# Convolution, transformer attention and state-space network; attention phase is changed

A Trainium2 kernel in raw Bass, and a series of changes to it. Each change is traced through the code, then its result is given.

The attention phase runs one lead period and then 32 periods, one per image and group of four heads, each of 16 steps. The tensor engine writes row-maximum products and the "extra" units (Q, K and V projections, turned maxima, denominators) into the three slots of `ring`, each slot 512 fp32 wide, in an order fixed by `period_units` for all but the final denominators. The vector engine reduces the maximum units and counts them in `max_done`, while the scalar engine takes the extra units out and counts them in `extra_done`; `wait_for_bank` makes each unit of that order wait for the count of the slot's earlier unit. Bfloat16 copies `QH` and `KH`, counted by `cast_done`, feed the maximum products, which run ahead of the scores of the next group. The sync engine loads images and stores results, ordered by `extra_ready`, `od_free` and `att_stored`.

## The inputs

The reference program's inputs, by name, type and shape:

~~~text
x: float32 [16, 64, 32, 32]
L0_conv_w_qkv: float32 [768, 64]
L0_conv_w_proj: float32 [64, 256]
L0_conv_b_proj: float32 [64]
L0_conv_g1: float32 [64]
L0_conv_beta1: float32 [64]
L0_conv_g2: float32 [64]
L0_conv_beta2: float32 [64]
L0_conv_w1: float32 [256, 64]
L0_conv_b1: float32 [256]
L0_conv_w2: float32 [64, 256]
L0_conv_b2: float32 [64]
L1_conv_w1: float32 [64, 64, 3, 3]
L1_conv_g1: float32 [64]
L1_conv_b1: float32 [64]
L1_conv_m1: float32 [64]
L1_conv_v1: float32 [64]
L1_conv_w2: float32 [64, 64, 3, 3]
L1_conv_g2: float32 [64]
L1_conv_b2: float32 [64]
L1_conv_m2: float32 [64]
L1_conv_v2: float32 [64]
L2_conv_weight: float32 [1, 64, 1, 1]
L2_conv_bias: float32 [1, 64, 1, 1]
L3_conv_ln_w: float32 [64]
L3_conv_ln_b: float32 [64]
L3_conv_W_in: float32 [256, 64]
L3_conv_conv_w: float32 [128, 4]
L3_conv_conv_b: float32 [128]
L3_conv_W_x: float32 [36, 128]
L3_conv_W_dt: float32 [128, 4]
L3_conv_b_dt: float32 [128]
L3_conv_A_log: float32 [128, 16]
L3_conv_Dp: float32 [128]
L3_conv_W_out: float32 [64, 128]
~~~

## The kernel

This version passes the check below. Parts that the changes do not touch are left out, as marked.

~~~python
from contextlib import ExitStack
import concourse.bass as bass
from concourse import mybir
ALU = mybir.AluOpType
ACT = mybir.ActivationFunctionType
F32 = mybir.dt.float32
BF16 = mybir.dt.bfloat16
AX_X = mybir.AxisListType.X
P = 128
NB, C, IMG = 16, 64, 32
S = IMG * IMG
HALF = S // 2
PAIRS = NB // 2
EPS = 1e-5
DMA = 16
HEADS, DH = 8, 32
INNER = HEADS * DH
GH = P // DH
GROUPS = HEADS // GH
SCALE = float(DH) ** -0.5
KB = S // P
FLIGHT = 4
def for_both_images(vector):
    return vector.rearrange("(a c o) -> a c o", a=1, o=1).broadcast_to([2, C, 1])
def layer_norm_phase(nc, sem, x_d, gain, shift, mean_m, out_d):
    with ExitStack() as ctx:
        sb = lambda name, shape, dt=F32: ctx.enter_context(nc.sbuf_tensor(name, shape, dt))
# ... lines 28 to 35 left out
        stats = [ctx.enter_context(nc.psum_tensor(f"ln_stats{u}", [P, S], F32)) for u in range(FLIGHT)]
# ... lines 37 to 44 left out
        ROUNDS = PAIRS // FLIGHT
        @block.sync
        def _(sp):
            def load(i, u):
                sp.wait_ge(xc_done, FLIGHT * i + u + 1)
                sp.dma_start(x[:, u, :], xv[bass.ds(FLIGHT * i + u, 1)].rearrange("a p s -> (a p) s")).then_inc(x_in[u // 2], DMA)
# ... lines 51 to 117 left out
def attention_phase(nc, sem, xn_d, wqkvT, ident_bf, attn_d):
    NG = NB * GROUPS
    STEPS = 2 * KB
    LATE = 3
    SUMMED = 4
    SLOTS = 3
    extra = {0: [("q", 0), ("k", 0)], 1: [("q", 1), ("k", 1), ("den", 1)], 4: [("turn", 1)], 6: [("v", 0), ("v", 1)],
             9: [("den", 0)], 12: [("turn", 0)]}
    MADE_AHEAD = ("q", "k", "v")
    def max_quad(s):
        return (0, STEPS - LATE + s) if s < LATE else (1, s - LATE)
    def executed(stage, kind, which, s):
        ahead = kind in MADE_AHEAD or (kind == "turn" and which == 0) or (kind == "max" and s >= LATE)
        if stage == "lead":
            return ahead
        if stage == "last":
            return not ahead
        return not (stage == "first" and kind == "den" and which == 1)
    def period_units(stage):
        found, at = [], 0
        for s in range(STEPS):
            plan = [("max", h) for h in (0, 1)] + extra.get(s, []) + [("max", h) for h in (2, 3)]
            for kind, which in plan:
                if executed(stage, kind, which, s):
                    found.append((s, kind, which, at % SLOTS))
                at += 1
        return found
    UNITS = {stage: period_units(stage) for stage in ("lead", "first", "mid", "last")}
    N_MAX = {stage: sum(u[1] == "max" for u in us) for stage, us in UNITS.items()}
    N_EXTRA = {stage: len(us) - N_MAX[stage] for stage, us in UNITS.items()}
    def stage_before(stage, grp):
        if stage == "first":
            return "lead"
        return "first" if isinstance(grp, int) and grp == 1 else "mid"
    def counted_before(n, grp):
        if isinstance(grp, int) and grp <= 0:
            return n["lead"] * (grp + 1)
        return n["lead"] + n["first"] + n["mid"] * (grp - 1)
    def unit_count(stage, grp, unit):
        is_max = unit[1] == "max"
        same = [u for u in UNITS[stage] if (u[1] == "max") == is_max]
        return counted_before(N_MAX if is_max else N_EXTRA, grp) + same.index(unit) + 1
    def unit_of(stage, kind, which, s=None):
        return next(u for u in UNITS[stage] if u[1:3] == (kind, which) and s in (None, u[0]))
    def same_bank_before(stage, grp, unit):
        at = UNITS[stage].index(unit)
        for u in reversed(UNITS[stage][:at]):
            if u[3] == unit[3]:
                return stage, grp, u
        if stage == "lead":
            return None
        was = stage_before(stage, grp)
        return was, grp - 1, [u for u in UNITS[was] if u[3] == unit[3]][-1]
    with ExitStack() as ctx:
        sb = lambda name, shape, dt=F32: ctx.enter_context(nc.sbuf_tensor(name, shape, dt))
        ps = lambda name, shape: ctx.enter_context(nc.psum_tensor(name, shape, F32))
        xn = sb("at_xn", [P, S])
        w = sb("at_w", [P, 3 * INNER])
        ident = sb("at_ident", [P, P], BF16)
        ones = sb("at_ones", [P, P])
        ones_bf = sb("at_ones_bf", [P, P], BF16)
        QT = sb("at_QT", [P, 2, S])
        KT = sb("at_KT", [P, 2, S])
        QH = sb("at_QH", [P, 2, S], BF16)
        KH = sb("at_KH", [P, 2, S], BF16)
        V = sb("at_V", [P, 2, KB, P])
        probs = sb("at_probs", [P, KB, GH, HALF])
        prob_sums = sb("at_prob_sums", [P, 2, GH, HALF])
        pmax = sb("at_pmax", [P, 2, KB, GH])
        negm = sb("at_negm", [P, KB, GH, DH], BF16)
        nrow = sb("at_nrow", [P, 2, HALF], BF16)
        lden = sb("at_lden", [P, HALF])
        rden = sb("at_rden", [P, HALF])
        att = sb("at_att", [P, 2, HALF])
        sc = ps("at_sc", [P, GH, HALF])
        ring = ps("at_ring", [P, SLOTS, HALF])
        O = ps("at_O", [P, HALF])
        names = ("consts_in", "consts_set", "xn_in", "max_ready", "max_done", "extra_ready", "extra_done", "cast_done",
                 "negm_done", "sc_ready", "exp_done", "pv_done", "pool_sums", "lden_done", "rden_done", "od_free")
        (consts_in, consts_set, xn_in, max_ready, max_done, extra_ready, extra_done, cast_done, negm_done, sc_ready,
         exp_done, pv_done, pool_sums, lden_done, rden_done, od_free) = (sem(f"at_{n}") for n in names)
        att_stored = [sem(f"at_att_stored{n}") for n in range(2)]
        block = ctx.enter_context(nc.Block())
        def hs(h):
            return slice(h * HALF, (h + 1) * HALF)
        def blk(k):
            return slice(k * P, (k + 1) * P)
        def head(h):
            return slice(h * DH, (h + 1) * DH)
        def first_groups(grp):
            return isinstance(grp, int) and grp <= 0
        def image_loop(eng, period):
            period(0, 0, "first")
            period(1, 1, "mid")
            with eng.Fori(1, NB - 1) as i:
                for g in range(GROUPS):
                    period(GROUPS * i + g, g, "mid")
            period(NG - 2, 0, "mid")
            period(NG - 1, 1, "last")
        @block.sync
        def _(sp):
            for rows in (slice(0, C), slice(C, P)):
                sp.dma_start(w[rows, :], wqkvT).then_inc(consts_in, DMA)
            sp.dma_start(ident[:], ident_bf).then_inc(consts_in, DMA)
            def load_x(b):
                for rows in (slice(0, C), slice(C, P)):
                    sp.dma_start(xn[rows, :], xn_d[bass.ds(b, 1)].rearrange("a c s -> (a c) s")).then_inc(xn_in, DMA)
            def store(b, g, half):
                sp.wait_ge(od_free, 2 * (GROUPS * b + g) + half + 1)
                sp.dma_start(attn_d[bass.ds(b, 1), g * P:(g + 1) * P, hs(half)].rearrange("a c s -> (a c) s"),
                             att[:, half, :]).then_inc(att_stored[half], DMA)
            def image(b, stage):
                if stage != "first":
                    store(b - 1, 1, 1)
                if stage != "last":
                    at = "first" if stage == "first" else "mid"
                    sp.wait_ge(extra_ready, unit_count(at, GROUPS * b, unit_of(at, "v", 1)))
                    load_x(b + 1)
                store(b, 0, 0)
                store(b, 0, 1)
                store(b, 1, 0)
            load_x(0)
            image(0, "first")
            with sp.Fori(1, NB - 1) as i:
                image(i, "mid")
            image(NB - 1, "last")
            store(NB - 1, 1, 1)
            for half in range(2):
                sp.wait_ge(att_stored[half], NG * DMA)
        @block.tensor
        def _(pe):
            pe.wait_ge(consts_in, 3 * DMA)
            pe.wait_ge(consts_set, 3)
            def wait_for_bank(stage, grp, unit):
                before = same_bank_before(stage, grp, unit)
                if before:
                    pe.wait_ge(max_done if before[2][1] == "max" else extra_done, unit_count(*before))
            def maxima(stage, grp, par, s, heads):
                later, quad = max_quad(s)
                if not executed(stage, "max", heads[0], s):
                    return
                p = par if later == 0 else 1 - par
                if quad == 0 and heads[0] == 0:
                    pe.wait_ge(cast_done, 2 * (grp + later) + 2)
                for h in heads:
                    unit = unit_of(stage, "max", h, s)
                    wait_for_bank(stage, grp, unit)
                    nc.tensor.matmul(ring[:, unit[3], :], QH[head(h), p, blk(quad // 2)], KH[head(h), p, hs(quad % 2)],
                                     start=True, stop=True).then_inc(max_ready, 1)
            def project(stage, grp, par, half):
                if not executed(stage, "q", half, 0):
                    return
                if half == 0 and par == 1:
                    pe.wait_ge(xn_in, (grp + 3) * DMA)
                units = [unit_of(stage, kind, half) for kind in "qk"]
                for n, unit in enumerate(units):
                    wait_for_bank(stage, grp, unit)
                    rows = slice(n * C, (n + 1) * C)
                    at = n * INNER + (1 - par) * P
                    nc.tensor.matmul(ring[:, unit[3], :], w[rows, at:at + P], xn[rows, hs(half)],
                                     start=True, stop=True).then_inc(extra_ready, 1)
            def values_projected(stage, grp, par):
                if not executed(stage, "v", 0, 6):
                    return
                units = [unit_of(stage, "v", n) for n in range(2)]
                for unit in units:
                    wait_for_bank(stage, grp, unit)
                at = 2 * INNER + (1 - par) * P
                for k in range(KB):
                    n = k % 2
                    rows = slice(n * C, (n + 1) * C)
                    m = nc.tensor.matmul(ring[:, units[n][3], blk(k // 2)], xn[rows, blk(k)], w[rows, at:at + P],
                                         start=True, stop=True)
                    if k >= KB - 2:
                        m.then_inc(extra_ready, 1)
            def turn(stage, grp, half):
                if not executed(stage, "turn", half, 0):
                    return
                unit = unit_of(stage, "turn", half)
                wait_for_bank(stage, grp, unit)
                pe.wait_ge(negm_done, 2 * (grp + 1 - half) + half + 1)
                for k in range(KB // 2):
                    m = nc.tensor.matmul(ring[:, unit[3], blk(k)], negm[:, half * KB // 2 + k, :, :].rearrange("p h d -> p (h d)"),
                                         ident[:], start=True, stop=True)
                m.then_inc(extra_ready, 1)
            def denominators(stage, grp, half):
                if not executed(stage, "den", half, 0):
                    return
                unit = unit_of(stage, "den", half)
                wait_for_bank(stage, grp, unit)
                pe.wait_ge(pool_sums, SUMMED * (2 * (grp - half) + half + 1))
                srcs = [probs[:, k, :, :] for k in range(SUMMED + 1, KB)] + [prob_sums[:, half, :, :]]
                for n, src in enumerate(srcs):
                    for h in range(GH):
                        m = nc.tensor.matmul(ring[head(h), unit[3], :], ones[:, head(h)], src[:, h, :],
                                             start=(n == 0), stop=(n == len(srcs) - 1))
                m.then_inc(extra_ready, 1)
            def scores(stage, grp, par, s):
                half, kb = divmod(s, KB)
                if kb == 0:
                    at = stage if half else stage_before(stage, grp)
                    pe.wait_ge(extra_done, unit_count(at, grp if half else grp - 1, unit_of(at, "turn", half)))
                for h in range(GH):
                    if h % 2 == 0 and not (stage == "first" and s == 0):
                        pe.wait_ge(exp_done, 2 * (STEPS * grp + s - 1) + h // 2 + 1)
                    nc.tensor.matmul(sc[:, h, :], KT[head(h), par, blk(kb)], QT[head(h), par, hs(half)], start=True, stop=False)
                for h in range(GH):
                    row = slice(h * DH, h * DH + 1)
                    m = nc.tensor.matmul(sc[:, h, :], ones_bf[row, :], nrow[row, half, :], start=False, stop=True)
                    if h % 2:
                        m.then_inc(sc_ready, 1)
            def values(grp, par, s):
                half, kb = divmod(s, KB)
                if kb == 0 and not (isinstance(grp, int) and grp == 0 and half == 0):
                    pe.wait_ge(od_free, 2 * grp + half)
                for h in range(GH):
                    m = nc.tensor.matmul(O[head(h), :], V[:, par, kb, head(h)], probs[:, kb, h, :],
                                         start=(kb == 0), stop=(kb == KB - 1))
                m.then_inc(pv_done, 1)
            def period(grp, par, stage):
                for s in range(STEPS):
                    if stage != "lead":
                        scores(stage, grp, par, s)
                    maxima(stage, grp, par, s, (0, 1))
                    if s < 2:
                        project(stage, grp, par, s)
                    if s % KB == 1 and stage != "lead":
                        denominators(stage, grp, 1 - s // KB)
                    if s == 4 or s == 12:
                        turn(stage, grp, 1 if s == 4 else 0)
                    if s == 6:
                        values_projected(stage, grp, par)
                    if stage != "lead":
                        if s == 0:
                            if stage != "first":
                                values(grp - 1, 1 - par, STEPS - 1)
                        elif s % KB == 2:
                            values(grp, par, s - 2)
                            values(grp, par, s - 1)
                        elif s % KB != 1:
                            values(grp, par, s - 1)
                    maxima(stage, grp, par, s, (2, 3))
                if stage == "last":
                    pe.wait_ge(exp_done, 2 * STEPS * NG)
                    values(grp, par, STEPS - 1)
                    D = ring[:, 0, :]
                    pe.wait_ge(max_done, counted_before(N_MAX, grp) + N_MAX["last"])
                    pe.wait_ge(extra_done, counted_before(N_EXTRA, grp) + N_EXTRA["last"])
                    pe.wait_ge(pool_sums, SUMMED * 2 * NG)
                    srcs = [probs[:, k, :, :] for k in range(SUMMED + 1, KB)] + [prob_sums[:, 1, :, :]]
                    for n, src in enumerate(srcs):
                        for h in range(GH):
                            m = nc.tensor.matmul(D[head(h), :], ones[:, head(h)], src[:, h, :],
                                                 start=(n == 0), stop=(n == len(srcs) - 1))
                    m.then_inc(extra_ready, 1)
            pe.wait_ge(xn_in, 2 * DMA)
            period(-1, 1, "lead")
            image_loop(pe, period)
        @block.scalar
        def _(act):
            nc.scalar.preload_act_table_set("natural_log_exp_and_others")
            def take(stage, grp, unit, to, func=ACT.Copy):
                act.wait_ge(extra_ready, unit_count(stage, grp, unit))
                nc.scalar.activation(to, ring[:, unit[3], :], func).then_inc(extra_done, 1)
            def reciprocal(count):
                act.wait_ge(extra_done, count)
                nc.scalar.activation(rden[:], lden[:], ACT.Exp, scale=-1.0).then_inc(rden_done, 1)
            def period(grp, par, stage):
                for s in range(STEPS):
                    half, kb = divmod(s, KB)
                    if stage != "lead":
                        if not (stage == "first" and half == 0):
                            act.wait_ge(pv_done, STEPS * grp + s - KB + 1)
                            if kb <= SUMMED:
                                act.wait_ge(pool_sums, SUMMED * (2 * grp + half - 1) + max(kb, 1))
                        for pair in range(2):
                            act.wait_ge(sc_ready, 2 * (STEPS * grp + s) + pair + 1)
                            two = slice(2 * pair, 2 * pair + 2)
                            nc.scalar.activation(probs[:, kb, two, :].rearrange("p h q -> p (h q)"),
                                                 sc[:, two, :].rearrange("p h q -> p (h q)"), ACT.Exp,
                                                 scale=SCALE).then_inc(exp_done, 1)
                    for kind, which in extra.get(s, []):
                        if not executed(stage, kind, which, s):
                            continue
                        unit = unit_of(stage, kind, which)
                        if kind in "qk":
                            take(stage, grp, unit, {"q": QT, "k": KT}[kind][:, 1 - par, hs(which)])
                        elif kind == "v":
                            if which == 0 and stage != "lead" and stage != "first":
                                act.wait_ge(pv_done, STEPS * grp)
                            take(stage, grp, unit, V[:, 1 - par, which::2, :])
                        elif kind == "turn":
                            take(stage, grp, unit, nrow[:, which, :])
                        else:
                            if not (stage == "first"):
                                act.wait_ge(rden_done, 2 * (grp - which) + which)
                            take(stage, grp, unit, lden[:], ACT.Ln)
                            if not (stage == "first"):
                                act.wait_ge(od_free, 2 * (grp - which) + which)
                            reciprocal(unit_count(stage, grp, unit))
                if stage == "last":
                    count = counted_before(N_EXTRA, grp) + N_EXTRA["last"] + 1
                    act.wait_ge(extra_ready, count)
                    act.wait_ge(rden_done, 2 * NG - 1)
                    nc.scalar.activation(lden[:], ring[:, 0, :], ACT.Ln).then_inc(extra_done, 1)
                    act.wait_ge(od_free, 2 * NG - 1)
                    reciprocal(count)
            period(-1, 1, "lead")
            image_loop(act, period)
        @block.vector
        def _(dve):
            nc.vector.memset(ones[:], 1.0).then_inc(consts_set, 1)
            nc.vector.memset(ones_bf[:], 1.0).then_inc(consts_set, 1)
            nc.vector.memset(negm[:], 0.0).then_inc(consts_set, 1)
            dve.wait_ge(consts_set, 3)
            def reduce(stage, grp, s, heads):
                if not executed(stage, "max", heads[0], s):
                    return
                _, quad = max_quad(s)
                for h in heads:
                    unit = unit_of(stage, "max", h, s)
                    dve.wait_ge(max_ready, unit_count(stage, grp, unit))
                    nc.vector.tensor_reduce(pmax[:, quad % 2, quad // 2, h:h + 1], ring[:, unit[3], :], AX_X, ALU.max,
                                            negate=True).then_inc(max_done, 1)
            def combine(stage, grp, s, half):
                if not executed(stage, "turn", half, s):
                    return
                dve.wait_ge(max_done, unit_count(stage, grp, unit_of(stage, "max", 3, s)))
                four = slice(half * KB // 2, (half + 1) * KB // 2)
                nc.vector.tensor_tensor(negm[:, four, :, 0], pmax[:, 0, four, :], pmax[:, 1, four, :], ALU.min)\
                    .then_inc(negm_done, 1)
            def cast(stage, grp, par):
                if not executed(stage, "q", 0, 0):
                    return
                for kind, src, to in (("q", QT, QH), ("k", KT, KH)):
                    dve.wait_ge(extra_done, unit_count(stage, grp, unit_of(stage, kind, 1)))
                    nc.vector.tensor_copy(to[:, 1 - par, :], src[:, 1 - par, :]).then_inc(cast_done, 1)
            def normalise(grp, half):
                dve.wait_ge(rden_done, 2 * grp + half + 1)
                dve.wait_ge(pv_done, STEPS * grp + KB * (half + 1))
                if not (isinstance(grp, int) and grp == 0):
                    dve.wait_ge(att_stored[half], grp * DMA)
                nc.vector.tensor_tensor(att[:, half, :], rden[:], O[:], ALU.mult).then_inc(od_free, 1)
            def period(grp, par, stage):
                for s in range(STEPS):
                    if s == 2 and stage not in ("lead", "first"):
                        normalise(grp - 1, 1)
                    if s == KB + 2 and stage != "lead":
                        normalise(grp, 0)
                    reduce(stage, grp, s, (0, 1))
                    if s == 2:
                        cast(stage, grp, par)
                    reduce(stage, grp, s, (2, 3))
                    if s == LATE - 1:
                        combine(stage, grp, s, 1)
                    if s == LATE + KB - 1:
                        combine(stage, grp, s, 0)
                if stage == "last":
                    normalise(grp, 1)
            period(-1, 1, "lead")
            image_loop(dve, period)
        @block.gpsimd
        def _(pool):
            def period(grp, par, stage):
                for half in range(2):
                    for k in range(1, SUMMED + 1):
                        pool.wait_ge(exp_done, 2 * (STEPS * grp + KB * half + k) + 2)
                        if k > 1:
                            pool.wait_ge(pool_sums, SUMMED * (2 * grp + half) + k - 1)
                        before = probs[:, 0, :, :] if k == 1 else prob_sums[:, half, :, :]
                        nc.gpsimd.tensor_tensor(prob_sums[:, half, :, :], before, probs[:, k, :, :], ALU.add).then_inc(pool_sums, 1)
            image_loop(pool, period)
def feed_forward_conv_phase(nc, sem, attn_d, x_d, wpT, b_proj, g2, beta2, w1T, b1, w2T, b2, mean_m,
                            c1, bn1, c2, bn2, out_d, total):
    ROUNDS = PAIRS // 2
    FF = w1T.shape[1]
    M = FF // P
    PADDED = IMG + 2
    KH = 3
    with ExitStack() as ctx:
        sb = lambda name, shape, dt=F32: ctx.enter_context(nc.sbuf_tensor(name, shape, dt))
        mm = sb("fc_mm", [P, P])
        wp = sb("fc_wp", [P, GROUPS, C])
        w1 = sb("fc_w1", [P, 2, FF])
        w2 = sb("fc_w2", [P, M, C])
        cw = sb("fc_cw", [P, 2, 2 * KH, C])
        cols = sb("fc_cols", [P, 12])
        b1c = sb("fc_b1c", [P, M])
        bn = sb("fc_bn", [P, 8])
        eps = sb("fc_eps", [P, 1])
        acc = sb("fc_acc", [P, 2])
        att = sb("fc_att", [P, 2, 2, GROUPS, S])
        x = sb("fc_x", [P, 2, S])
        y = sb("fc_y", [P, 2, S])
# ... lines 512 to 521 left out
        A = [ctx.enter_context(nc.psum_tensor(f"fc_A{u}", [P, S], F32)) for u in range(2)]
        B = [ctx.enter_context(nc.psum_tensor(f"fc_B{u}", [P, S], F32)) for u in range(2)]
        (cleared, eps_set, first_in, consts_in, vectors_in, bn_ln, bn_inv, bn_tmp, bn_done, proj_done, y_done, mean_done, yc_done, sq_done, var_done,
         ln_done, rstd_done, xhat_done, yn_done, ff1_done, relu_done, ff2_done, y2_done, pad1_first, pad1_second, conv1_done, c1_done, pad2_second,
         conv2_done, res_done, out_done, out_free, total_done) = (
            sem(f"fc_{n}") for n in ("cleared", "eps_set", "first_in", "consts_in", "vectors_in", "bn_ln", "bn_inv", "bn_tmp", "bn_done", "proj_done", "y_done",
                                     "mean_done", "yc_done", "sq_done", "var_done", "ln_done", "rstd_done", "xhat_done",
                                     "yn_done", "ff1_done", "relu_done", "ff2_done", "y2_done", "pad1_first", "pad1_second",
# ... lines 530 to 538 left out
        N_MATRICES, N_VECTORS = 1 + 2 + 2 * 3, M + len(vectors)
        def hs(h):
            return slice(h * HALF, (h + 1) * HALF)
        def first(t, u, b):
            return t[0:C, u, b, 1:1 + IMG, 1:1 + IMG]
        def second(t, u, b):
            return t[C:P, u, b, 1:1 + IMG, 0:IMG]
        def lines(h):
            return slice(h * IMG // 2, (h + 1) * IMG // 2)
        def rows(b):
            return slice(b * C, (b + 1) * C)
        def img(t):
            return t.rearrange("p (r c) -> p r c", c=IMG)
        def passes(eng, a_pass):
            with eng.Fori(0, ROUNDS - 1) as i:
                a_pass((i, 0), (i, 1))
                a_pass((i, 1), (i + 1, 0))
            a_pass((ROUNDS - 1, 0), (ROUNDS - 1, 1))
            a_pass((ROUNDS - 1, 1), None)
        @block.sync
        def _(sp):
# ... lines 560 to 573 left out
            for n, c in enumerate((c1, c2)):
                taps = c.rearrange("i (y x) o -> i y x o", y=KH)
                for x_tap, to in enumerate((cw[0:C, n, 0:KH, :], cw[C:P, n, 0:KH, :], cw[0:C, n, KH:, :])):
                    sp.dma_start(to, taps[:, :, x_tap, :]).then_inc(consts_in, DMA)
            load(0, 1)
            with sp.Fori(1, ROUNDS) as i:
# ... lines 580 to 582 left out
        def _(pe):
            pe.sem_inc(proj_done, 2)
            pe.wait_ge(first_in, 2 * DMA)
            def statistics(dst, src, u, done):
                for h in range(2):
                    m = nc.tensor.matmul(dst[u][:, hs(h)], mm[:], src[:, u, hs(h)], start=True, stop=True)
                m.then_inc(done, 1)
            def conv(dst, src, n, u, h):
                for t in range(2 * KH):
                    y0, x0 = h * IMG // 2 + t % KH, 2 * (t // KH)
# ... lines 593 to 597 left out
            def project(i, u):
                pe.wait_ge(in_sem[u], (i + 1) * (2 * GROUPS + 1) * DMA)
                pe.wait_ge(c1_done, 4 * i + 2 * u + 2)
                for h in range(2):
# ... lines 602 to 606 left out
            def means(i, u):
                pe.wait_ge(y_done, 2 * i + u + 3)
                statistics(B, y, u, mean_done)
            def variances(i, u):
                pe.wait_ge(sq_done, 2 * i + u + 1)
                statistics(A, sq, u, var_done)
# ... lines 613 to 667 left out
            def squares(i, u):
                act.wait_ge(yc_done, 2 * i + u + 1)
                nc.scalar.activation(sq[:, u, :], yc[:, u, :], ACT.Square).then_inc(sq_done, 1)
# ... lines 671 to 679 left out
            def pad(i, u):
                act.wait_ge(y2_done, 2 * i + u + 1)
                for b in range(2):
                    m = nc.scalar.activation(first(pad1, u, b), img(y2[rows(b), u, :]), ACT.Copy)
                m.then_inc(pad1_first, 1)
            def relu_conv1(i, u, h):
                act.wait_ge(conv1_done, 4 * i + 2 * u + h + 1)
                for b in range(2):
                    m = nc.scalar.activation(first(pad2, u, b)[:, lines(h), :], img(A[u][rows(b), :])[:, lines(h), :],
                                             ACT.Relu, bias=bn[rows(b), 2:3], scale=bn[rows(b), 1:2])
                m.then_inc(c1_done, 1)
# ... lines 691 to 709 left out
        def _(dve):
# ... lines 711 to 714 left out
            for n in range(2):
                nc.vector.memset(cw[C:P, n, KH:, :], 0.0).then_inc(cleared, 1)
            nc.vector.memset(total[:], 0.0).then_inc(total_done, 2)
            for n in range(2):
# ... lines 719 to 727 left out
            def add_x(i, u):
                dve.wait_ge(proj_done, 2 * i + u + 3)
                nc.vector.scalar_tensor_tensor(out=y[:, u, :], in0=A[u][:], scalar=cols[:, 0:1], in1=x[:, u, :],
                                               op0=ALU.add, op1=ALU.add).then_inc(y_done, 1)
            def centre(i, u):
                dve.wait_ge(mean_done, 2 * i + u + 1)
                nc.vector.tensor_tensor(yc[:, u, :], y[:, u, :], B[u][:], ALU.subtract).then_inc(yc_done, 1)
            def scale(i, u):
                dve.wait_ge(rstd_done, 2 * i + u + 1)
                nc.vector.tensor_tensor(yn[:, u, :], yc[:, u, :], rstd[:, u, :], ALU.mult).then_inc(xhat_done, 1)
                dve.wait_ge(xhat_done, 2 * i + u + 1)
                nc.vector.tensor_scalar(yn[:, u, :], yn[:, u, :], cols[:, 1:2], cols[:, 2:3], ALU.mult, ALU.add)\
                    .then_inc(yn_done, 1)
# ... lines 741 to 748 left out
            def copy_conv1(i, u, h):
                dve.wait_ge(c1_done, 4 * i + 2 * u + h + 5)
                for b in range(2):
                    m = nc.vector.tensor_copy(second(pad2, u, b)[:, lines(h), :], first(pad2, u, b)[:, lines(h), :])
                m.then_inc(pad2_second, 1)
# ... lines 754 to 789 left out
def whitening_phase(nc, sem, x_d, total, pair_m, mask_m, ident_m, centred, wm):
    NC, ITERATIONS = 16, 5
    ROUNDS = PAIRS // 2
    with ExitStack() as ctx:
        sb = lambda name, shape, dt=F32: ctx.enter_context(nc.sbuf_tensor(name, shape, dt))
# ... lines 795 to 809 left out
        turned = [ctx.enter_context(nc.psum_tensor(f"wh_turned{u}", [P, S], F32)) for u in range(2)]
        product = [ctx.enter_context(nc.psum_tensor(f"wh_product{u}", [P, P], F32)) for u in range(2)]
        small = ctx.enter_context(nc.psum_tensor("wh_small", [P, P], F32))
# ... lines 813 to 846 left out
            def product_of(a, b, after, n=P):
                pe.wait_ge(dve_step, after)
                nc.tensor.matmul(small[:, 0:n], a, b, start=True, stop=True).then_inc(pe_step, 1)
# ... lines 850 to 875 left out
        def _(dve):
            nc.vector.memset(gram[:], 0.0).then_inc(gram_done, 2)
            dve.wait_ge(mean_sum, 1)
            nc.vector.tensor_scalar(mean[:], small[:, 0:1], 1.0 / (NB * S), None, ALU.mult).then_inc(mean_done, 1)
            dve.wait_ge(mean_done, 1)
            dve.sem_inc(xc_done, 2)
# ... lines 882 to 903 left out
            dve.wait_ge(dve_step, 5)
            nc.vector.tensor_reduce(col[:, 0:1], diag[:], AX_X, ALU.add).then_inc(dve_step, 1)
            dve.wait_ge(pe_step, 3)
            nc.vector.reciprocal(col[:, 1:2], small[:, 0:1]).then_inc(dve_step, 1)
# ... lines 908 to 923 left out
def whiten_norm_phase(nc, sem, x, wm, weight, bias, ln_w, ln_b, mean_m, xw_d, xn_d):
    ROUNDS = PAIRS // FLIGHT
    with ExitStack() as ctx:
        sb = lambda name, shape, dt=F32: ctx.enter_context(nc.sbuf_tensor(name, shape, dt))
# ... lines 928 to 935 left out
        bank = [ctx.enter_context(nc.psum_tensor(f"wn_bank{u}", [P, S], F32)) for u in range(FLIGHT)]
# ... lines 937 to 945 left out
        def _(sp):
# ... lines 947 to 949 left out
            for dst in (xw_d, xn_d):
                sp.dma_start(dst[NB], x[0:C, 0, :]).then_inc(filled, DMA)
            sp.wait_ge(filled, 2 * DMA)
        @block.tensor
# ... lines 954 to 1014 left out
def state_space_phase(nc, sem, xn_d, xw_d, w_inT, conv_w, conv_b, w_xT, w_dtT, b_dt, a_log, d_p, w_outT,
                      select_m, ident_m, out_d):
    DI, KC = conv_w.shape
    N = a_log.shape[1]
    R = w_dtT.shape[0]
    assert DI == P and 2 * N == 32
    DEPTH = 4
    assert N % DEPTH == 0
    with ExitStack() as ctx:
        sb = lambda name, shape, dt=F32: ctx.enter_context(nc.sbuf_tensor(name, shape, dt))
        ps = lambda name: ctx.enter_context(nc.psum_tensor(name, [P, S], F32))
# ... lines 1026 to 1064 left out
        block = ctx.enter_context(nc.Block())
        def hs(h):
            return slice(h * HALF, (h + 1) * HALF)
        TURN = 3
        LEAD = DEPTH - 2
        AT_X, AT_CONV, AT_Z, AT_BC, AT_REST, AT_MID, AT_DT, AT_LOW, AT_DELTA = 3, 4, 8, 9, 10, 11, 12, 12, 13
        def loop_steps(b, par):
            return [(b, par, n) for n in range(TURN, N)] + [(b + 1, 1 - par, n) for n in range(TURN)]
        def ahead(b, par, n, k):
            return (b, par, n + k) if n + k < N else (b + 1, 1 - par, n + k - N)
        @block.sync
        def _(sp):
            def load(dst, src, b, done):
                sp.dma_start(dst, src[bass.ds(b, 1)].rearrange("a c s -> (a c) s")).then_inc(done, DMA)
            sp.dma_start(w_in[0:C, :], w_inT).then_inc(xn_in, DMA)
            load(xn[0:C, :], xn_d, 0, xn_in)
# ... lines 1081 to 1090 left out
            def store(b):
                sp.wait_ge(res_done, b + 2)
                sp.dma_start(out_d[bass.ds(b, 1)].rearrange("a c s -> (a c) s"), res[:]).then_inc(stored, DMA)
            def image(b, par):
                sp.wait_ge(gate_done, b + 1)
                load(xn[0:C, :], xn_d, b + 1, xn_in)
                if not isinstance(b, int) or b:
                    store(b - 1)
                    sp.wait_ge(stored, b * DMA)
                    sp.sem_inc(res_free, 1)
                load(xw[:, 1 - par, :], xw_d, b + 1, xw_in)
# ... lines 1102 to 1107 left out
            store(NB - 1)
            sp.wait_ge(stored, NB * DMA)
            sp.wait_ge(xw_in, (NB + 1) * DMA)
        @block.tensor
        def _(pe):
# ... lines 1113 to 1138 left out
            def spread(dst, first, b, par, n):
                for h in range(2):
                    m = nc.tensor.matmul(dst[:, hs(h)], select[:, first + n, :], bc[0:3 * 2 * N, par, hs(h)],
                                         start=True, stop=True)
                return m
            def spread_b(b, par, n):
                if n == 0:
                    pe.wait_ge(low_done, b + 1)
                pe.wait_ge(b_copied, b * N + n + 1)
                spread(Bp, 0, b, par, n).then_inc(b_ready, 1)
# ... lines 1149 to 1188 left out
        def _(act):
            act.sem_inc(b_copied, 1)
            def take_x(b):
                act.wait_ge(aux_ready, 4 * b + 1)
                act.wait_ge(conv_step, KC * b + 1)
                nc.scalar.activation(xpad[:, KC - 1:], aux[:], ACT.Copy).then_inc(xpad_done, 1)
            def gates(b, par):
                act.wait_ge(aux_ready, 4 * b + 2)
                nc.scalar.activation(gate[:, par, :], aux[:], ACT.Silu).then_inc(gate_done, 1)
                act.wait_ge(conv_step, KC * (b + 1) + 1)
                nc.scalar.activation(u_in[:, par, :], cv[1][:], ACT.Silu).then_inc(u_done, 1)
                nc.scalar.preload_act_table_set("natural_log_exp_and_others")
            def take_dt(b):
                act.wait_ge(aux_ready, 4 * b + 3)
                nc.scalar.activation(dt[2 * N:2 * N + R, :], aux[2 * N:2 * N + R, :], ACT.Copy).then_inc(dt_done, 1)
            def middles(b, par):
                act.wait_ge(rest_done, b + 1)
                nc.scalar.activation(bc_mid[:], bc_rest[:], ACT.Copy).then_inc(mid_done, 1)
                nc.scalar.activation(bc[2 * N:4 * N, par, :], bc_rest[:], ACT.Copy).then_inc(mid_done, 1)
            def softplus(b):
# ... lines 1209 to 1214 left out
                act.wait_ge(abs_done, b + 1)
                nc.scalar.activation(soft[0][:], soft[0][:], ACT.Exp, scale=-1.0).then_inc(exp_done, 1)
                act.wait_ge(exp_done, b + 1)
                nc.scalar.activation(soft[1][:], soft[0][:], ACT.Ln, bias=1.0).then_inc(soft_done, 1)
            take_x(0)
# ... lines 1220 to 1226 left out
            def copy_b(b, par, n):
                act.wait_ge(b_ready, b * N + n + 1)
                act.wait_ge(drive_done, b * N + n + 1)
                nc.scalar.activation(bsb[:, n % DEPTH, :], Bp[:], ACT.Copy).then_inc(b_copied, 1)
            def make_decay(b, par, n):
                if n == 0:
                    act.wait_ge(delta_done, b + 1)
                act.wait_ge(state_done, b * N + n + 1)
                nc.scalar.activation(decay[:, n % DEPTH, :], delta[:, par, :], ACT.Exp, scale=a_neg[:, n:n + 1])\
                    .then_inc(decay_done, 1)
# ... lines 1237 to 1260 left out
        def _(dve):
# ... lines 1262 to 1281 left out
            def high(b, par):
                dve.wait_ge(aux_ready, 4 * b + 3)
                nc.vector.tensor_copy(bc[0:2 * N, par, :], aux[0:2 * N, :]).then_inc(hi_done, 1)
            def take_rest(b, par):
                dve.wait_ge(hi_done, b + 1)
                nc.vector.tensor_tensor(bc_rest[:], aux[0:2 * N, :], bc[0:2 * N, par, :], ALU.subtract).then_inc(rest_done, 1)
            def low(b, par):
                dve.wait_ge(mid_done, 2 * b + 2)
                nc.vector.tensor_tensor(bc[4 * N:6 * N, par, :], bc_rest[:], bc_mid[:], ALU.subtract).then_inc(low_done, 1)
            def steps_of(b, par):
                dve.wait_ge(soft_done, b + 1)
                nc.vector.scalar_tensor_tensor(out=delta[:, par, :], in0=lin[:], scalar=0.0, in1=soft[1][:],
                                               op0=ALU.max, op1=ALU.add).then_inc(delta_done, 1)
                dve.wait_ge(delta_done, b + 1)
            for k in range(KC):
# ... lines 1297 to 1303 left out
            def scan(b, par, n):
                dve.wait_ge(decay_done, b * N + n + 1)
                dve.wait_ge(drive_done, b * N + n + 1 + DEPTH)
                nc.vector.tensor_tensor_scan(state[:, n % 2, :], decay[:, n % DEPTH, :], drive[:, n % DEPTH, :], 0.0,
                                             ALU.mult, ALU.add).then_inc(state_done, 1)
            def see(b, par, n):
                dve.wait_ge(state_done, b * N + n + 1 + DEPTH)
                dve.wait_ge(c_ready, b * N + n + 1)
                dve.wait_ge(y_ready, b * N + n + 1)
                nc.vector.tensor_tensor(seen[:, n % DEPTH, :], state[:, n % 2, :], Cp[:], ALU.mult).then_inc(seen_done, 1)
# ... lines 1314 to 1360 left out
            def make_du(b, par):
                pool.wait_ge(delta_done, b + 1)
                pool.wait_ge(u_done, b + 1)
                nc.gpsimd.tensor_tensor(du[:, par, :], delta[:, par, :], u_in[:, par, :], ALU.mult).then_inc(du_done, 1)
            def step(b, par, n):
                make_drive(*ahead(b, par, n, LEAD))
# ... lines 1367 to 1378 left out
def conv_transformer_ssm(nc, a, out):
    with ExitStack() as ctx:
        def sem(name):
            return ctx.enter_context(nc.semaphore(name))
        def scratch(name, shape):
            return nc.dram_tensor(name, shape, F32, kind="Internal").ap()
# ... lines 1385 to 1389 left out
        total = ctx.enter_context(nc.sbuf_tensor("total", [P, 1], F32))
        wm = ctx.enter_context(nc.sbuf_tensor("wm", [P, P], F32))
# ... lines 1392 to 1398 left out
        with nc.sbuf_tensor("x_centred", [P, PAIRS, S], F32) as centred:
# ... lines 1400 to 1405 left out
def kernel(**inputs):
# ... lines 1407 to 1424 left out
    arrays["select_m"] = np.repeat(np.tile(np.eye(32), (3, 1))[:, :, None], P, axis=2).astype(ml_dtypes.bfloat16)
    nc = bacc.Bacc("TRN2", target_bir_lowering=False, num_devices=1)
    sent, args = {}, {}
    for name, v in arrays.items():
        v = np.ascontiguousarray(v)
        sent[f"in_{name}"] = v
        args[name] = nc.dram_tensor(f"in_{name}", v.shape, mybir.dt.from_np(v.dtype), kind="ExternalInput").ap()
    out = nc.dram_tensor("out", (NB, C, IMG, IMG), F32, kind="ExternalOutput").ap()
# ... lines 1433 to 1436 left out
~~~

## The check

Each version is built for the chip and then run in the instruction-level simulator with its race detector on. The run must end, and the outputs must be finite and agree with the reference within bounds. A version can fail by a data race (a PSUM bank conflict among them), a semaphore race, a deadlock, NaN or inf, wrong values, a read of memory that it has not written, or a refusal by the build. The simulator fills memory that was never written with NaN and refuses most reads of bytes that still belong to an earlier tile.

## Change 1, to the kernel above

~~~diff
--- before.py
+++ after.py
@@ -183,7 +183,7 @@
         V = sb("at_V", [P, 2, KB, P])
         probs = sb("at_probs", [P, KB, GH, HALF])
         prob_sums = sb("at_prob_sums", [P, 2, GH, HALF])
-        pmax = sb("at_pmax", [P, 2, KB, GH])
+        pmax = sb("at_pmax", [P, KB, GH, 2])
         negm = sb("at_negm", [P, KB, GH, DH], BF16)
         nrow = sb("at_nrow", [P, 2, HALF], BF16)
         lden = sb("at_lden", [P, HALF])
@@ -206,12 +206,14 @@
             return slice(h * DH, (h + 1) * DH)
         def first_groups(grp):
             return isinstance(grp, int) and grp <= 0
+        def casts(grp, kind, which):
+            return 4 * (grp + 1) + 2 * which + "qk".index(kind) + 1
         def image_loop(eng, period):
             period(0, 0, "first")
             period(1, 1, "mid")
-            with eng.Fori(1, NB - 1) as i:
-                for g in range(GROUPS):
-                    period(GROUPS * i + g, g, "mid")
+            with eng.Fori(0, NB // 2 - 1) as i:
+                for g in range(2 * GROUPS):
+                    period(2 * GROUPS * i + GROUPS + g, g % GROUPS, "mid")
             period(NG - 2, 0, "mid")
             period(NG - 1, 1, "last")
         @block.sync
@@ -238,8 +240,9 @@
                 store(b, 1, 0)
             load_x(0)
             image(0, "first")
-            with sp.Fori(1, NB - 1) as i:
-                image(i, "mid")
+            with sp.Fori(0, NB // 2 - 1) as i:
+                for n in range(2):
+                    image(2 * i + 1 + n, "mid")
             image(NB - 1, "last")
             store(NB - 1, 1, 1)
             for half in range(2):
@@ -252,13 +255,15 @@
                 before = same_bank_before(stage, grp, unit)
                 if before:
                     pe.wait_ge(max_done if before[2][1] == "max" else extra_done, unit_count(*before))
+                    if before[2][1] in "qk":
+                        pe.wait_ge(cast_done, casts(before[1], *before[2][1:3]))
             def maxima(stage, grp, par, s, heads):
                 later, quad = max_quad(s)
                 if not executed(stage, "max", heads[0], s):
                     return
                 p = par if later == 0 else 1 - par
                 if quad == 0 and heads[0] == 0:
-                    pe.wait_ge(cast_done, 2 * (grp + later) + 2)
+                    pe.wait_ge(cast_done, 4 * (grp + later) + 4)
                 for h in heads:
                     unit = unit_of(stage, "max", h, s)
                     wait_for_bank(stage, grp, unit)
@@ -437,21 +442,21 @@
                 for h in heads:
                     unit = unit_of(stage, "max", h, s)
                     dve.wait_ge(max_ready, unit_count(stage, grp, unit))
-                    nc.vector.tensor_reduce(pmax[:, quad % 2, quad // 2, h:h + 1], ring[:, unit[3], :], AX_X, ALU.max,
+                    nc.vector.tensor_reduce(pmax[:, quad // 2, h, quad % 2:quad % 2 + 1], ring[:, unit[3], :], AX_X, ALU.max,
                                             negate=True).then_inc(max_done, 1)
             def combine(stage, grp, s, half):
                 if not executed(stage, "turn", half, s):
                     return
                 dve.wait_ge(max_done, unit_count(stage, grp, unit_of(stage, "max", 3, s)))
                 four = slice(half * KB // 2, (half + 1) * KB // 2)
-                nc.vector.tensor_tensor(negm[:, four, :, 0], pmax[:, 0, four, :], pmax[:, 1, four, :], ALU.min)\
-                    .then_inc(negm_done, 1)
-            def cast(stage, grp, par):
-                if not executed(stage, "q", 0, 0):
+                nc.vector.tensor_reduce(negm[:, four, :, 0], pmax[:, four, :, :], AX_X, ALU.min).then_inc(negm_done, 1)
+            def cast(stage, grp, par, which):
+                if not executed(stage, "q", which, which):
                     return
-                for kind, src, to in (("q", QT, QH), ("k", KT, KH)):
-                    dve.wait_ge(extra_done, unit_count(stage, grp, unit_of(stage, kind, 1)))
-                    nc.vector.tensor_copy(to[:, 1 - par, :], src[:, 1 - par, :]).then_inc(cast_done, 1)
+                for kind, to in (("q", QH), ("k", KH)):
+                    unit = unit_of(stage, kind, which)
+                    dve.wait_ge(extra_ready, unit_count(stage, grp, unit))
+                    nc.vector.tensor_copy(to[:, 1 - par, hs(which)], ring[:, unit[3], :]).then_inc(cast_done, 1)
             def normalise(grp, half):
                 dve.wait_ge(rden_done, 2 * grp + half + 1)
                 dve.wait_ge(pv_done, STEPS * grp + KB * (half + 1))
@@ -465,8 +470,8 @@
                     if s == KB + 2 and stage != "lead":
                         normalise(grp, 0)
                     reduce(stage, grp, s, (0, 1))
-                    if s == 2:
-                        cast(stage, grp, par)
+                    if s < 2:
+                        cast(stage, grp, par, s)
                     reduce(stage, grp, s, (2, 3))
                     if s == LATE - 1:
                         combine(stage, grp, s, 1)
~~~

The change has cast copy each half of Q and K straight from ring into QH and KH after extra_ready, reorders pmax for a reducing combine, and unrolls the image loops by two. Two things are to be checked: whether cast and take never touch one ring bank at the same time, and whether wait_for_bank keeps a ring slot unwritten until its cast_done count is reached.

In the lead, `period_units` gives q 0 index 2, hence slot 2, and its `unit_count` is 1. `take` waits for `extra_ready` 1, and the scalar engine reads `ring[:, 2, :]` into `QT`. `cast` waits for `extra_ready` 1 too, and the vector engine reads the same slot into `QH`. One tensor increment releases both. `take` ends in `extra_done` and `cast` in `cast_done`, and neither engine waits for the other's count before its read.

A slot is 512 fp32, one 2 KiB bank, and both reads span 128 partitions. The Trainium skill, page "PSUM — Partial Sum Buffer", states that two engines on one bank and quadrant collide, a scalar read beside a vector read included. So the two reads of q 0 are an unordered conflict.

In `wait_for_bank`, the next writer of slot 2 is q 1, which waits for `extra_done` 1 and `casts` 1; k 1 waits for 2 and 2. Those numbers follow `cast`'s order, so the slot stays unwritten long enough. That holds the tensor engine behind both readers, yet leaves the readers racing each other.

Verdict: it fails with a data race.

Result: the version failed with a data race.

~~~text
PsumBankConflict: PSUM bank conflict (core 0): Activation READ(at_ring) and the earlier DVE READ(at_ring) both use PSUM bank 6, partitions 0-31, and nothing orders them: the earlier instruction is DVE instruction #29 and engine Activation is only synchronized with DVE instructions through #28. Two engines may not access one 2048-byte PSUM bank within the same 32-partition quadrant at the same time, reads included and whether or not their bytes overlap (here partitions 0-127 on DVE and 0-127 on Activation): the bank is one single-ported RAM per partition and the hardware does not arbitrate. On trn2 the NEFF runs to completion and NRT reports TRAINIUM_NC_ERROR_TYPE_PSUM_COLLISION (NRT_EXEC_COMPLETED_WITH_ERR, code 1004), a colliding read can return corrupted data and a colliding Activation or DVE write is mostly dropped; measured for every pairing of a PE write, an Activation read or write and a DVE read or write in one block, clean across quadrants and across banks. Order the two with a semaphore wait, or put them on different banks. (neuron-cc's scheduler fences such pairs, in a pass concourse does not run; Tile serializes the accesses to each PSUM bank.)
[cut]
~~~

## Change 2, to the kernel above

~~~diff
--- before.py
+++ after.py
@@ -193,9 +193,9 @@
         ring = ps("at_ring", [P, SLOTS, HALF])
         O = ps("at_O", [P, HALF])
         names = ("consts_in", "consts_set", "xn_in", "max_ready", "max_done", "extra_ready", "extra_done", "cast_done",
-                 "negm_done", "sc_ready", "exp_done", "pv_done", "pool_sums", "lden_done", "rden_done", "od_free")
+                 "negm_done", "sc_ready", "exp_done", "pv_done", "pool_sums", "lden_done", "rden_done", "od_free", "att_done")
         (consts_in, consts_set, xn_in, max_ready, max_done, extra_ready, extra_done, cast_done, negm_done, sc_ready,
-         exp_done, pv_done, pool_sums, lden_done, rden_done, od_free) = (sem(f"at_{n}") for n in names)
+         exp_done, pv_done, pool_sums, lden_done, rden_done, od_free, att_done) = (sem(f"at_{n}") for n in names)
         att_stored = [sem(f"at_att_stored{n}") for n in range(2)]
         block = ctx.enter_context(nc.Block())
         def hs(h):
@@ -206,12 +206,14 @@
             return slice(h * DH, (h + 1) * DH)
         def first_groups(grp):
             return isinstance(grp, int) and grp <= 0
+        def casts(grp, kind, which):
+            return 4 * (grp + 1) + 2 * which + "qk".index(kind) + 1
         def image_loop(eng, period):
             period(0, 0, "first")
             period(1, 1, "mid")
-            with eng.Fori(1, NB - 1) as i:
-                for g in range(GROUPS):
-                    period(GROUPS * i + g, g, "mid")
+            with eng.Fori(0, NB // 2 - 1) as i:
+                for g in range(2 * GROUPS):
+                    period(2 * GROUPS * i + GROUPS + g, g % GROUPS, "mid")
             period(NG - 2, 0, "mid")
             period(NG - 1, 1, "last")
         @block.sync
~~~

The change adds a semaphore att_done and a helper casts, and makes image_loop run two images per iteration while the sync engine's loop still runs one. Two things are to be checked: whether image_loop still visits groups 2 to 29 once each, in order and with the right parity, and whether the sync engine's waits on extra_ready and od_free still match the counts those periods produce.

`eng.Fori(0, NB // 2 - 1)` makes 7 trips of 4 periods. The group is `2 * GROUPS * i + GROUPS + g`, or 4i + 2 + g: 2 to 5 on the first trip, 26 to 29 on the last. The parity `g % GROUPS` equals the group's own parity, because 4i + 2 is even. Groups 0, 1, 30 and 31 keep their explicit calls, so all 32 run once, in order. The loop variable never stands for group 1, so `stage_before` answers "mid" rightly for each looped group.

For image b the sync engine waits for `extra_ready` at 7 + 9 + 10(2b - 1) + 8, or 20b + 14. The tensor engine enters group 2b with 16 + 10(2b - 1) counts, and v 1 is the eighth extra unit of a "mid" period: image 1 needs 34 and group 2 reaches 34 there. `store` waits for `od_free` at 2(2b + g) + half + 1, and `normalise` adds one per group and half in that order. Trips of the two loops meet only through rising semaphore counts, these and those of `xn_in` and `att_stored`. No printed line uses `att_done` or calls `casts`.

Verdict: it passes the check.

Result: the version passed the check.

## Change 3, on top of change 2

~~~diff
--- before.py
+++ after.py
@@ -183,7 +183,7 @@
         V = sb("at_V", [P, 2, KB, P])
         probs = sb("at_probs", [P, KB, GH, HALF])
         prob_sums = sb("at_prob_sums", [P, 2, GH, HALF])
-        pmax = sb("at_pmax", [P, 2, KB, GH])
+        pmax = sb("at_pmax", [P, KB, GH, 2])
         negm = sb("at_negm", [P, KB, GH, DH], BF16)
         nrow = sb("at_nrow", [P, 2, HALF], BF16)
         lden = sb("at_lden", [P, HALF])
@@ -193,9 +193,9 @@
         ring = ps("at_ring", [P, SLOTS, HALF])
         O = ps("at_O", [P, HALF])
         names = ("consts_in", "consts_set", "xn_in", "max_ready", "max_done", "extra_ready", "extra_done", "cast_done",
-                 "negm_done", "sc_ready", "exp_done", "pv_done", "pool_sums", "lden_done", "rden_done", "od_free", "att_done")
+                 "negm_done", "sc_ready", "exp_done", "pv_done", "pool_sums", "lden_done", "rden_done", "od_free")
         (consts_in, consts_set, xn_in, max_ready, max_done, extra_ready, extra_done, cast_done, negm_done, sc_ready,
-         exp_done, pv_done, pool_sums, lden_done, rden_done, od_free, att_done) = (sem(f"at_{n}") for n in names)
+         exp_done, pv_done, pool_sums, lden_done, rden_done, od_free) = (sem(f"at_{n}") for n in names)
         att_stored = [sem(f"at_att_stored{n}") for n in range(2)]
         block = ctx.enter_context(nc.Block())
         def hs(h):
@@ -240,8 +240,9 @@
                 store(b, 1, 0)
             load_x(0)
             image(0, "first")
-            with sp.Fori(1, NB - 1) as i:
-                image(i, "mid")
+            with sp.Fori(0, NB // 2 - 1) as i:
+                for n in range(2):
+                    image(2 * i + 1 + n, "mid")
             image(NB - 1, "last")
             store(NB - 1, 1, 1)
             for half in range(2):
@@ -254,13 +255,15 @@
                 before = same_bank_before(stage, grp, unit)
                 if before:
                     pe.wait_ge(max_done if before[2][1] == "max" else extra_done, unit_count(*before))
+                    if before[2][1] in "qk":
+                        pe.wait_ge(cast_done, casts(before[1], *before[2][1:3]))
             def maxima(stage, grp, par, s, heads):
                 later, quad = max_quad(s)
                 if not executed(stage, "max", heads[0], s):
                     return
                 p = par if later == 0 else 1 - par
                 if quad == 0 and heads[0] == 0:
-                    pe.wait_ge(cast_done, 2 * (grp + later) + 2)
+                    pe.wait_ge(cast_done, 4 * (grp + later) + 4)
                 for h in heads:
                     unit = unit_of(stage, "max", h, s)
                     wait_for_bank(stage, grp, unit)
@@ -439,21 +442,21 @@
                 for h in heads:
                     unit = unit_of(stage, "max", h, s)
                     dve.wait_ge(max_ready, unit_count(stage, grp, unit))
-                    nc.vector.tensor_reduce(pmax[:, quad % 2, quad // 2, h:h + 1], ring[:, unit[3], :], AX_X, ALU.max,
+                    nc.vector.tensor_reduce(pmax[:, quad // 2, h, quad % 2:quad % 2 + 1], ring[:, unit[3], :], AX_X, ALU.max,
                                             negate=True).then_inc(max_done, 1)
             def combine(stage, grp, s, half):
                 if not executed(stage, "turn", half, s):
                     return
                 dve.wait_ge(max_done, unit_count(stage, grp, unit_of(stage, "max", 3, s)))
                 four = slice(half * KB // 2, (half + 1) * KB // 2)
-                nc.vector.tensor_tensor(negm[:, four, :, 0], pmax[:, 0, four, :], pmax[:, 1, four, :], ALU.min)\
-                    .then_inc(negm_done, 1)
-            def cast(stage, grp, par):
-                if not executed(stage, "q", 0, 0):
+                nc.vector.tensor_reduce(negm[:, four, :, 0], pmax[:, four, :, :], AX_X, ALU.min).then_inc(negm_done, 1)
+            def cast(stage, grp, par, which):
+                if not executed(stage, "q", which, which):
                     return
-                for kind, src, to in (("q", QT, QH), ("k", KT, KH)):
-                    dve.wait_ge(extra_done, unit_count(stage, grp, unit_of(stage, kind, 1)))
-                    nc.vector.tensor_copy(to[:, 1 - par, :], src[:, 1 - par, :]).then_inc(cast_done, 1)
+                for kind, to in (("q", QH), ("k", KH)):
+                    unit = unit_of(stage, kind, which)
+                    dve.wait_ge(extra_done, unit_count(stage, grp, unit))
+                    nc.vector.tensor_copy(to[:, 1 - par, hs(which)], ring[:, unit[3], :]).then_inc(cast_done, 1)
             def normalise(grp, half):
                 dve.wait_ge(rden_done, 2 * grp + half + 1)
                 dve.wait_ge(pv_done, STEPS * grp + KB * (half + 1))
@@ -467,8 +470,8 @@
                     if s == KB + 2 and stage != "lead":
                         normalise(grp, 0)
                     reduce(stage, grp, s, (0, 1))
-                    if s == 2:
-                        cast(stage, grp, par)
+                    if s < 2:
+                        cast(stage, grp, par, s)
                     reduce(stage, grp, s, (2, 3))
                     if s == LATE - 1:
                         combine(stage, grp, s, 1)
~~~

The change drops att_done, has cast copy each half of Q and K from ring after extra_done, reorders pmax for a reducing combine, and unrolls the sync loop by two. Two things are to be checked: whether the casts counts in wait_for_bank hold each ring slot until its copy is done, and whether the waits among tensor, scalar and vector engines form no cycle around cast.

q 0, k 0, q 1 and k 1 have indices 2, 3, 8 and 9, in slots 2, 0, 2 and 0. In a full period their slots are next written by the maxima at 5, 6, 11 and 12. Each of these finds a "q" or "k" in `before` and waits for both `extra_done` and `casts`, which is 4(grp + 1) + 1 to 4(grp + 1) + 4, the order in which `cast` counts. In the lead, q 1 waits for 1, k 1 for 2, and the maxima at 17 and 18 for 3 and 4. Since `cast` itself waits for `extra_done`, the scalar read, the vector read and the next write follow one another.

The vector engine's order is `reduce` of heads 0 and 1, `cast`, `reduce` of heads 2 and 3, the order in which the tensor engine issues those units. `cast` at step s needs the take of step s. That take needs projections issued earlier, and those need from the vector engine only work that stands before this `cast`. The scalar engine never waits for `cast_done`. At step 3, `maxima` asks for 4(grp + 2), exactly what four casts per period from the lead on supply, so no circle closes.

Verdict: it passes the check.

Result: the version passed the check.

## Change 4, on top of change 3

~~~diff
--- before.py
+++ after.py
@@ -263,7 +263,7 @@
                     return
                 p = par if later == 0 else 1 - par
                 if quad == 0 and heads[0] == 0:
-                    pe.wait_ge(cast_done, 4 * (grp + later) + 4)
+                    pe.wait_ge(cast_done, 2 * (grp + later) + 2)
                 for h in heads:
                     unit = unit_of(stage, "max", h, s)
                     wait_for_bank(stage, grp, unit)
~~~

The change lowers the cast_done threshold that maxima waits for before its first quad from four per group to two per group. Two things are to be checked: whether the casts into QH and KH that each matmul of maxima reads are complete before it in every stage, the lead included, and whether the cast_done waits in wait_for_bank order those reads wherever the lowered threshold does not.

Quad 0 comes at step 3 with `later` 1, so the threshold is 2(grp + 1) + 2, while `cast` adds four per period from the lead on. In the lead the threshold is 2, the counts of q 0 and k 0. The first matmul, quad 0 of head 0, reads `QH` columns of `blk(0)` and `KH` columns of `hs(0)`, which lie in those two halves. From group 0 on, the threshold alone lies below the 4(grp + 2) that all four copies bring.

In the lead, `wait_for_bank` finds q 1 before the head 0 matmul, index 17 in slot 2, and asks for 3. Head 1, index 18 in slot 0, finds k 1 and asks for 4. Every later quad stands behind that wait on the same queue.

In "first" and "mid" periods, the step 1 maxima at indices 11 and 12 follow q 1 and k 1 in their slots. They wait for 4(grp + 1) + 3 and 4(grp + 1) + 4, two steps before quad 0. "last" executes no quad 0. Every `QH` and `KH` read is thus ordered after its copy.

Verdict: it passes the check.

Result: the version passed the check.

## Change 5, to the kernel above

~~~diff
--- before.py
+++ after.py
@@ -258,7 +258,7 @@
                     return
                 p = par if later == 0 else 1 - par
                 if quad == 0 and heads[0] == 0:
-                    pe.wait_ge(cast_done, 2 * (grp + later) + 2)
+                    pe.wait_ge(cast_done, 4 * (grp + later) + 4)
                 for h in heads:
                     unit = unit_of(stage, "max", h, s)
                     wait_for_bank(stage, grp, unit)
~~~

The change raises the cast_done threshold that maxima waits for before its first quad from two per group to four per group, leaving cast as it was. Two things are to be checked: whether the increments that cast makes reach the threshold in the lead and every later period, and whether the vector engine can reach each needed cast without work that the tensor engine issues after that wait.

`cast` runs at `s == 2` and makes two copies, q and k, each adding 1 to `cast_done`. The lead, with grp -1, thus brings the count to 2, and each later period but the last adds 2. `maxima` meets quad 0 at step 3 with `later` 1, so in the lead it now waits for 4 * 0 + 4 = 4. The lead's own casts leave two increments missing.

The third increment belongs to `cast` of period 0. On the vector engine, the lead's `reduce` calls stand before it, and the first of them waits for `max_ready` 1. That increment comes from the matmul of quad 0, head 0, which the tensor engine issues only after its wait for `cast_done` 4. So the tensor engine waits for a cast, the cast stands behind a reduction, and the reduction waits for the tensor engine.

The others stop behind this circle. The scalar engine has taken four extra units and waits at v 0 for `extra_ready` 5. The sync engine waits in image 0 for 14, the v 1 of group 0. Gpsimd waits for an `exp_done` that no scores will bring.

Verdict: it deadlocks.

Result: the version deadlocked.

~~~text
DeadlockException: Deadlock detected!
simulate(): machine quiescent with 30 timeline(s) still parked — deadlock:
  core 0 I-328: parked on SemWait { wait: SyncWait { sync_type: semaphore, id: 120, ant_name: Some("at_extra_ready"), wait_mode: sem_ge_imm, wait_value: Some(14), wait_reg: None }, receive_overhead_ns: 0 }
  core 0 I-3597: parked on SemWait { wait: SyncWait { sync_type: semaphore, id: 120, ant_name: Some("at_extra_ready"), wait_mode: sem_ge_imm, wait_value: Some(5), wait_reg: None }, receive_overhead_ns: 8 }
  core 0 I-3599: parked on DeviceAcquire { device: Engine { engine: Activation, component: WAIT_STAGE }, role: OTHER, parts: DeviceParts { mask: 65535, mode: 0 } }
  core 0 I-3601: parked on DeviceAcquire { device: Engine { engine: Activation, component: WAIT_STAGE }, role: OTHER, parts: DeviceParts { mask: 65535, mode: 0 } }
[cut]
~~~
